# A change to a kernel

A Trainium2 kernel in raw Bass. Each change is traced through the code before it is run; then its result is given, and at the end why.

## The inputs

From the reference program:

~~~python
kernel_name = 'mk_xattn_ffn_d2_seqx_r4_4503e3'
~~~

The reference program's inputs, by name, type and shape:

~~~text
x: float32 [2, 512, 512]
ctx_2048: float32 [2, 1024, 512]
L0_ffn_gate_w: float32 [8, 512]
L0_ffn_w1: float32 [8, 512, 1024]
L0_ffn_w2: float32 [8, 1024, 512]
L0_ffn_w3: float32 [8, 512, 1024]
L1_xattn_Wq: float32 [512, 512]
L1_xattn_bq: float32 [512]
L1_xattn_Wkv: float32 [512, 1024]
L1_xattn_bkv: float32 [1024]
L1_xattn_Wp: float32 [512, 512]
L1_xattn_bp: float32 [512]
L1_ffn_w_gate: float32 [2048, 512]
L1_ffn_w_up: float32 [2048, 512]
L1_ffn_w_down: float32 [512, 2048]
L1_ffn_ln_weight: float32 [2048]
~~~

## The kernel

This version passes the check below. Parts that the changes do not touch are left out, as marked.

~~~python
from contextlib import ExitStack
import concourse.bass as bass
from concourse import mybir
F32 = mybir.dt.float32
BF16 = mybir.dt.bfloat16
F16 = mybir.dt.float16
I16 = mybir.dt.int16
I32 = mybir.dt.int32
U8 = mybir.dt.uint8
ALU = mybir.AluOpType
ACT = mybir.ActivationFunctionType
X = mybir.AxisListType.X
BYTES = {F32: 4, I32: 4, BF16: 2, F16: 2, I16: 2, U8: 1}
P = 128
B, SQ, SK, D = 2, 512, 1024, 512
H, HD = 16, 32
T = B * SQ
NT = T // P
NC = B * SK // P
KC = D // P
E, EH = 8, 1024
EC = EH // P
SLOTS = 2 * T // P + E - 1
FI = 2048
FC = FI // P
UNITS = B * H
QT, KT = SQ // P, SK // P
HALF = KT - QT
WID = [SQ if k < HALF else SQ - P * (k - HALF) for k in range(KT)]
OFF = [sum(WID[:k]) for k in range(KT)]
NP = sum(WID)
KBLK, QBLK = 4, 4
KROW = KBLK * HD
VROW = KROW + 2
QROW = QBLK * HD
K3 = 3 * HD
K2 = 2 * HD
MAGIC = 12582912.0
LN255 = 5.541263545158426
MASKED = -1.0e30
F16_UNIT = 2.0 ** -24
PBUFS, TBUFS = 6, 4
SCALE = float(HD) ** -0.5
LN_EPS, RMS_EPS = 1e-5, 1e-6
SBUFS = 3
CONSTS = 14
LN_STEPS = 3 * NT + 6
R_ASSIGNED, R_SLOTS, R_STEPS = 17, 28, 35
R_FIRST, R_GATHER, R_LAST = R_STEPS + 2 * NT, R_STEPS + 2 * NT + 8, R_STEPS + 4 * NT + 9
LAST_AT = float((SLOTS - 1) * P)
GT = NT // 2
LN_APPLIED = (LN_STEPS + 2 * GT + 6, LN_STEPS + 4 * GT + 12)
LN_BASE = (0, LN_STEPS, 2 * LN_STEPS + 6, 2 * LN_STEPS + 6 + 2 * NT)
X4_TURNS = (13, 15, 17, 19)
HIDDEN_TURNS = (24, 26)
LN_AT, RMS_AT = 8, 20
def at(u):
    return u + 1
def past(u, n):
    return not isinstance(u, int) or u >= n
def within(u, n):
    return not isinstance(u, int) or u < n
def sweep(eng, n, body, tail=1):
    for u in range(2):
        body(u, u, 0, u == 0, u == n - 1)
    pairs = max((n - 2 - tail) // 2, 0)
    if pairs:
        with eng.Fori(1, pairs + 1) as i:
            body(2 * i, 0, i, False, False)
            body(2 * i + 1, 1, i, False, False)
    for u in range(2 + 2 * pairs, n):
        body(u, u % 2, u // 2, False, u == n - 1)
def sweep4(eng, n, body):
    for u in range(4):
        body(u, u, 0, u == 0, u == n - 1)
    with eng.Fori(1, n // 4 - 1) as i:
        for a in range(4):
            body(4 * i + a, a, i, False, False)
    for u in range(n - 4, n):
        body(u, u % 4, u // 4, False, u == n - 1)
def turn_rows(pe, rows, ready, base, turned, copied, banks, ident):
    for t in range(NT):
        pe.wait_ge(ready, base + t + 1)
        if t >= 2:
            pe.wait_ge(copied, t - 1)
        for c in range(KC):
            ins = pe.transpose(banks[t % 2][:, c * P:(c + 1) * P], rows[:, t, c * P:(c + 1) * P], ident)
        ins.then_inc(turned, 1)
def program(nc, x, ctx_in, gate_w, w1, w2, w3, Wq, bq, Wkv, bkv, Wp, bp, w_gate, w_up, w_down, ln_w, out):
    with ExitStack() as stack:
        def sem(name):
            return stack.enter_context(nc.semaphore(name))
        ARENA = 207 * 1024
        arena = stack.enter_context(nc.sbuf_tensor("arena", [P, ARENA], U8))
        scores = stack.enter_context(nc.psum_tensor("scores", [P, 6 * 512], F32))
        bank4, bank5 = scores[:, 2048:2560], scores[:, 2560:3072]
        bank6 = stack.enter_context(nc.psum_tensor("bank6", [P, 512], F32))
        bank7 = stack.enter_context(nc.psum_tensor("bank7", [P, 512], F32))
        class Region:
            def __init__(self, start, end=ARENA):
                self.start, self.at, self.end = start, start, end
            def take(self, dtype, *shape):
                n = BYTES[dtype]
                for s in shape:
                    n *= s
                view = arena[:, self.at:self.at + n].bitcast(dtype)
                self.at += (n + 31) // 32 * 32
                assert self.at <= self.end, "the region is full"
                names = "abcdef"[:len(shape)]
                if len(shape) > 1:
                    sizes = {names[i]: shape[i] for i in range(len(shape))}
                    view = view.rearrange(f"p ({' '.join(names)}) -> p {' '.join(names)}", **sizes)
                return view
        kst_d = nc.dram_tensor("kst_d", (H, K3, B * SK), BF16, kind="Internal").ap()
        qst_d = nc.dram_tensor("qst_d", (H, K3, T), BF16, kind="Internal").ap()
        xs_d = nc.dram_tensor("xs_d", (SLOTS * P, D), F32, kind="Internal").ap()
        tern_d = nc.dram_tensor("tern_d", (3, P, FI * D // P), BF16, kind="Internal").ap()
        v_d = nc.dram_tensor("v_d", (NC, P, D), F32, kind="Internal").ap()
        ys_d = nc.dram_tensor("ys_d", ((SLOTS - 1) * P, D), F32, kind="Internal").ap()
# ... lines 120 to 123 left out
        svrow = keep.take(F32, D)
        idf = keep.take(F32, P)
        idb = keep.take(BF16, P)
        mask_q = keep.take(BF16, P)
# ... lines 128 to 142 left out
        X_IN = 16 * NT // 2
# ... lines 144 to 220 left out
        XT = rm.take(F32, KC, T)
# ... lines 222 to 229 left out
        WCOLS = 4 * D
# ... lines 231 to 236 left out
        WT_AT = ARENA - 2 * 2 * FI * KC
        wT = [Region(WT_AT + w * 2 * FI * KC).take(BF16, FC, KC, P) for w in range(2)]
        rq = Region(base, WT_AT)
        XT3 = rq.take(F32, KC, T)
        wp_sb = rq.take(F32, KC, D)
        bp_row = rq.take(F32, D)
        oh = rq.take(F32, NT, D)
# ... lines 244 to 275 left out
        def last_bank(t):
            return scores[:, t * 512:(t + 1) * 512] if t < 4 else (bank4, bank5, bank6, bank7)[t - 4][:, :]
# ... lines 278 to 294 left out
        def context_parts(u):
            rows = kvrow.rearrange("p b h t c -> p b h (t c)")
            view = rows[:, bass.ds(u // KT, 1), :, bass.ds((u % KT) * KROW, KBLK * HD)]
            return view.rearrange("p b h (c d) -> p (b h) c d", d=HD)
        def by_pe(n):
            return n % TBUFS == TBUFS - 1
        def p16_tile(n):
            i = n % PBUFS
            return p16[i // 2][:, i % 2]
        def pT_tile(n):
            i = n % TBUFS
            return pT[i // 2][:, i % 2]
        def pT_words(n):
            return pT_tile(n).rearrange("p c n -> p (c n)").bitcast(I32)
        def o_bank(t):
            if t in (GT, GT + 1):
                return scores[:, 1024 + (t % 2) * 512:1536 + (t % 2) * 512]
            return (bank6, bank7)[t % 2][:, :]
        def x4_bank(t):
            return ((bank4, bank5), (bank6, bank7))[t // GT][t % 2]
        w_rows = [w_gate, w_up, w_down.rearrange("o (c n) -> (o c) n", n=D)]
        def by_head(row):
            return row.rearrange("p (h d) -> p h d", h=H)
        def each(col, shape):
            return col.rearrange("p (n o) -> p n o", o=1).broadcast_to([P] + shape)
# ... lines 320 to 345 left out
        moe_added = sem("moe_added")
# ... lines 347 to 356 left out
        p_turned, pT_made = sem("p_turned"), sem("pT_made")
        av_done, a_post = sem("av_done"), sem("a_post")
        o_turned, oT_ready, o_proj, o_added = (sem(n) for n in ("o_turned", "oT_ready", "o_proj", "o_added"))
# ... lines 360 to 374 left out
        def _(sp):
            k_rows = kst_d.rearrange("h r n -> (h r) n").rearrange("(m p) n -> p m n", p=P)
            def load_ctx(u):
                if u >= 4:
                    sp.wait_ge(ctx_turned, u - 3)
                    sp.wait_ge(c1_done, u - 3)
                    sp.wait_ge(cr_done, u - 3)
                sp.dma_start(cin[u % 4], ctx_t[u]).then_inc(ctx_loaded[u % 4], 16)
            def load_pieces(u):
                if u >= 2:
                    sp.wait_ge(wpiece_done, u - 1)
                for w in range(3):
                    sp.dma_start(wpiece[u % 2][:, w], w_rows[w][u * P:(u + 1) * P, :]).then_inc(wpiece_loaded[u % 2], 16)
            def load_x(t):
                if t >= 2:
                    sp.wait_ge(ln_step, 2 * (t - 1))
                sp.dma_start(xres[:, t], x_t[:, t]).then_inc(x_loaded[t % 2], 16)
            def store_v(u):
                sp.wait_ge(vf_done, u + 1)
                sp.dma_start(v_d[u], vf[:, u % 2]).then_inc(v_stored[u % 2], 16)
            def turn_k(u):
                sp.wait_ge(krow_ready, u + 1)
                if u >= 2:
                    sp.wait_ge(kst_stored[u % 2], 16 * (u // 2))
                sp.dma_start_transpose(kTbuf[u % 2], krow[u % 2].rearrange("p h c d -> p (h c d)")).then_inc(kT_in[u % 2], 16)
# ... lines 400 to 415 left out
            def stage_turned(u):
                a, k = u % 4, u // 4
                b, h = divmod(u, H)
                if b == 0:
                    sp.wait_ge(qs_step, 4 + 2 * (h // (H // 2)))
                else:
                    sp.wait_ge(ones_set, 11)
                if u >= 4:
                    sp.wait_ge(st_done, KT * (u - 3))
                sp.dma_start_transpose(kA[a], kvrow[:, b, h].rearrange("p t c -> p (t c)")).then_inc(kq_in[a], 16)
                sp.dma_start_transpose(qA[a], qrow[:, b, h].rearrange("p t c -> p (t c)")).then_inc(kq_in[a], 16)
            def stage_copies(u):
                a, k = u % 4, u // 4
                b, h = divmod(u, H)
                sp.wait_ge(kq_in[a], 32 * (k + 1))
                sp.dma_start(kC[a][0:K2], kA[a][0:K2]).then_inc(kq_copied[a], 16)
                sp.dma_start(qC[a][0:K2], qA[a][HD:HD + K2]).then_inc(kq_copied[a], 16)
                if u >= 2:
                    sp.wait_ge(pv_done, 4 * (u - 1))
                sp.dma_start(vst[u % 2][:, :, 0:KROW], kvrow[:, b, h]).then_inc(v_in[u % 2], 16)
# ... lines 436 to 476 left out
            def load_keys(h):
                sp.dma_start(khead[h % 2][0:K3, :], kst_d[h]).then_inc(k_loaded[h % 2], 16)
            def load_queries(h):
                sp.dma_start(qhead[h % 2][0:K3, :], qst_d[h]).then_inc(k_loaded[h % 2], 16)
            sp.wait_ge(moe_added, 3 * NT)
            load_keys(0)
            load_keys(1)
            q_rows = qst_d.rearrange("h r n -> (h r) n").rearrange("(m p) n -> p m n", p=P)
            def stage_q(u):
                sp.wait_ge(kT_in[u % 2], 16 * (NC // 2 + u // 2 + 1))
                if u >= 2:
                    sp.wait_ge(q0_in[u % 2], X_IN + 16 * (u // 2))
                    sp.wait_ge(qst_stored[u % 2], 16 * (u // 2))
                sp.dma_start(qhead[0][0:K3, u * P:(u + 1) * P], qTbuf[u % 4][0:K3, 0]).then_inc(q0_in[u % 2], 16)
                sp.dma_start(q_rows[:, :, u * P:(u + 1) * P], qTbuf[u % 4]).then_inc(qst_stored[u % 2], 16)
# ... lines 492 to 505 left out
            for n in range(H * NT):
                h, t = divmod(n, NT)
                if not by_pe(n):
                    if n >= TBUFS:
                        sp.wait_ge(av_done, n - TBUFS + 1)
                    sp.wait_ge(p_ready, n + 1)
                    sp.dma_start_transpose(pT_tile(n), p16_tile(n).bitcast(F16)).then_inc(pT_in[n % TBUFS], 16)
                if t == NT - 1 and h + 2 < H:
                    sp.wait_ge(s_done, 2 * NT * (h + 1))
                    load_keys(h + 2)
                    load_queries(h + 2)
            sp.wait_ge(a_post, 3 * H)
            sp.dma_start_transpose(wdT.rearrange("p c m n -> p (c m) n"), tern_d[2]).then_inc(wT_in, 16)
            sp.dma_start(lnw, ln_w.partition_broadcast(P)).then_inc(lnw_loaded, 16)
# ... lines 520 to 524 left out
        def _(pool):
            n = 0
            def made(ins):
                nonlocal n
                ins.then_inc(consts_made, 1)
                n += 1
                pool.wait_ge(consts_made, n)
# ... lines 532 to 600 left out
            def load_chunk(g):
                w, c, a = g // 4, g % 4, g % 2
                if w < 2:
                    src = w_rows[w].rearrange("(o p) n -> p o n", p=P)[:, 4 * c:4 * c + 4]
                    pool.dma_start(wchunk[a].rearrange("p (o n) -> p o n", n=D), src).then_inc(w_in[a], 16)
                else:
                    pool.dma_start(wchunk[a], w_down[c * P:(c + 1) * P, :]).then_inc(w_in[a], 16)
            def f(ins):
                ins.then_inc(w_step, 1)
# ... lines 610 to 635 left out
            def stage_v(u, a):
                pool.tensor_copy(vhead[a], vint[:, :, bass.ds(u * HD, HD)]).then_inc(v_staged, 1)
            def make_bias(h, t):
                n = NT * h + t
                i = n % SBUFS
                pool.wait_ge(s_read, 2 * n + 2)
                pool.tensor_scalar(ebias[i], nmx[i][:, 0:1], nmx[i][:, 1:2], LN255, ALU.min, ALU.add).then_inc(bias_ready, 1)
            def bias_head(h):
                for t in range(NT):
                    make_bias(h, t)
                    if t == NT - 2 and 0 < h < H - 1:
                        pool.wait_ge(av_done, 8 * h)
                        stage_v(h + 1, (h + 1) % 2)
            pool.wait_ge(moe_added, 3 * NT)
            pool.wait_ge(v_made, 3 * NC // 4)
            stage_v(0, 0)
# ... lines 652 to 664 left out
        def _(pe):
            pe.wait_ge(consts_made, CONSTS)
            def turn_ctx(u, a, k):
                pe.wait_ge(ctx_loaded[a], 16 * (k + 1))
                if past(u, 2):
                    pe.wait_ge(ctxT_ready, at(u - 2))
                for c in range(KC):
                    ins = pe.transpose((bank6, bank4)[a % 2][:, c * P:(c + 1) * P], cin[a][:, c * P:(c + 1) * P], idf)
                ins.then_inc(ctx_turned, 1)
# ... lines 674 to 693 left out
            def smax(u, b, t, k):
                s = 1024 * (t % 2)
                if t == 0:
                    pe.wait_ge(kq_in[b], 32 * (k + 1))
                if past(u, 1) or t >= 2:
                    pe.wait_ge(max_done, QT * u + t - 1)
                q = qA[b][:, t]
                keys = kA[b].rearrange("p t n -> p (t n)")
                pe.matmul(scores[:, s:s + 512], q, keys[:, 0:512], start=True, stop=True)
                n = (t + 1) * P
                pe.matmul(scores[:, s + 512:s + 512 + n], q, keys[:, 512:512 + n], start=True, stop=False)
                pe.matmul(scores[:, s + 512 + n - P:s + 512 + n], idb, mask_q, start=False, stop=True).then_inc(smax_done, 1)
            def turn_m(u, b):
                pe.wait_ge(m_step, 2 * u + 2)
                view = bank6[:].bitcast(BF16)
                for t in range(QT):
                    ins = pe.transpose(view[K2:K2 + 2, t * P:(t + 1) * P], mparts[:, t, 0:2], idb)
                ins.then_inc(m_turned, 1)
# ... lines 712 to 784 left out
            def turn_xn(t):
                pe.wait_ge(ln_step, LN_APPLIED[t // GT] + t + 1)
                if t >= 2:
                    pe.wait_ge(xT_ready, t if t <= GT + 1 else t + 1)
                bank = (bank4, bank5)[t % 2]
                for c in range(KC):
                    ins = pe.transpose(bank[:, c * P:(c + 1) * P], xn[:, t, c * P:(c + 1) * P], idf)
                ins.then_inc(xn_turned, 1)
            def group_logits(g):
                pe.wait_ge(xT_ready, GT + 1 if g == 0 else NT + 2)
                for c in range(KC):
                    ins = pe.matmul(scores[0:E, g * 512:(g + 1) * 512], gwT[:, c], XT[:, c, g * 512:(g + 1) * 512], start=c == 0, stop=c == KC - 1)
                ins.then_inc(logits_done, 1)
            def turn_logits(g):
                pe.wait_ge(xT_ready, GT + 2 if g == 0 else NT + 3)
                for t in range(g * GT, (g + 1) * GT):
                    ins = pe.transpose(bank7[:, t * E:(t + 1) * E], lgT[0:E, t * P:(t + 1) * P], idf[0:E, 0:E])
                ins.then_inc(logits_done, 1)
            for t in range(GT):
# ... lines 804 to 818 left out
            def turn_slot(u, a, k):
                pe.wait_ge(xs_loaded[a], 16 * (k + a))
                for c in range(KC):
                    ins = pe.transpose(bank6[:, c * P:(c + 1) * P], xsin[a][:, c * P:(c + 1) * P], idf)
                ins.then_inc(xs_turned, 1)
            for t in range(NT):
# ... lines 825 to 829 left out
            pe.wait_ge(r_step, R_LAST)
            for g, bank in enumerate((bank4, bank5)):
                for t in range(4):
                    ins = pe.transpose(bank[:, t * P:(t + 1) * P], ohl[:, 4 * g + t], idf)
                ins.then_inc(oh_turned, 1)
            def slot(u, a, k, first, last):
# ... lines 836 to 846 left out
                if not last:
                    turn_slot(u + 1, 1 - a, k + a)
                for half, bank in enumerate((bank4, bank5)):
                    pe.wait_ge(h_done, 2 * u + half + 1)
                    if first:
                        pe.wait_ge(ohT_ready, half + 1)
                    for c in range(4):
                        ins = pe.transpose(bank[:, c * P:(c + 1) * P], hb[:, (4 * half + c) * P:(4 * half + c + 1) * P], idf)
                    ins.then_inc(h_turned, 1)
                pe.wait_ge(w2_loaded[a], 16 * (k + 1))
                for half, ready in enumerate((hT0_ready, hT1_ready)):
                    pe.wait_ge(ready, at(u))
                    if half == 0 and not first:
# ... lines 860 to 871 left out
            def turn_x(t):
                pe.wait_ge(x3_ready, t + 1)
                if t >= 2:
                    pe.wait_ge(x3T_ready, t - 1)
                for c in range(KC):
                    ins = pe.transpose(scores[:, (t % 2) * 512 + c * P:(t % 2) * 512 + (c + 1) * P], xn3[:, t, c * P:(c + 1) * P], idf)
                ins.then_inc(x3_turned, 1)
            def project_q(u):
                pe.wait_ge(x3T_ready, u + 1)
                if u >= 2:
                    pe.wait_ge(qf_done, u - 1)
                s = 1024 + (u % 2) * 512
                for c in range(KC):
                    ins = pe.matmul(scores[:, s:s + 512], XT3[:, c, u * P:(u + 1) * P], wq_sb[:, c, :], start=c == 0, stop=c == KC - 1)
                ins.then_inc(q_proj, 1)
            for t in range(QT):
                turn_x(t)
            pe.wait_ge(wq_loaded, 32)
            project_q(0)
            project_q(1)
            for t in range(QT, NT):
                turn_x(t)
            for u in range(2, NT):
                project_q(u)
            def a1_scores(n):
                h, t = divmod(n, NT)
                if t == 0:
                    pe.wait_ge(k_loaded[h % 2], 32 * (h // 2 + 1) - 16 * (1 - h % 2))
                if h == 0:
                    pe.wait_ge(q0_in[t % 2], X_IN + 16 * (t // 2 + 1))
                for m in (2 * n, 2 * n + 1):
                    if m >= 2:
                        pe.wait_ge(s_read, m - 1)
                    for j in range(2):
                        s = (m % 2) * 1024 + j * 512
                        ins = pe.matmul(scores[:, s:s + 512], qhead[h % 2][0:K3, t * P:(t + 1) * P], khead[h % 2][0:K3, s:s + 512], start=True, stop=True)
                    ins.then_inc(s_done, 1)
            def a1_turn(n):
                pe.wait_ge(p_ready, n + 1)
                words = p16_tile(n).bitcast(F32)
                for g, bank in enumerate((bank4, bank5)):
                    if n >= TBUFS:
                        pe.wait_ge(pT_made, 2 * (n // TBUFS) - 1 + g)
                    for c in range(4):
                        ins = pe.transpose(bank[:, c * P:(c + 1) * P], words[:, (4 * g + c) * P:(4 * g + c + 1) * P], idf)
                    ins.then_inc(p_turned, 1)
            def a1_pv(n):
                h, t = divmod(n, NT)
                bank = (bank6, bank7)[h % 2]
                if by_pe(n):
                    pe.wait_ge(pT_made, 2 * (n // TBUFS) + 2)
                    pairs = pT_tile(n).rearrange("p c n -> p (c n)").rearrange("p (m q o) -> p m o q", m=NC // 2, o=2)
                    tiles = [pairs[:, c // 2, c % 2] for c in range(NC)]
                else:
                    pe.wait_ge(pT_in[n % TBUFS], 16 * (n // TBUFS + 1))
                    tiles = [pT_tile(n)[:, c] for c in range(NC)]
                if t == 0:
                    pe.wait_ge(v_staged, h + 1)
                    if h >= 2:
                        pe.wait_ge(a_post, 3 * (h - 1))
                for c in range(NC):
                    ins = pe.matmul(bank[:, t * HD:(t + 1) * HD], tiles[c], vhead[h % 2][:, c], start=c == 0, stop=c == NC - 1)
                ins.then_inc(av_done, 1)
            pe.wait_ge(qf_done, NT)
            pe.wait_ge(h_done, 2 * SLOTS)
            for n in range(H * NT + 6):
                if n < H * NT:
                    a1_scores(n)
                if 0 <= n - 3 < H * NT and by_pe(n - 3):
                    a1_turn(n - 3)
                if 0 <= n - 6 < H * NT and by_pe(n - 6):
                    a1_pv(n - 6)
                if 0 <= n - 5 < H * NT and not by_pe(n - 5):
                    a1_pv(n - 5)
            def turn_o(t):
                if t >= 2:
                    pe.wait_ge(oT_ready, t - 1)
                else:
                    pe.wait_ge(moe_added, 3 * NT)
                bank = (bank4, bank5)[t % 2]
                for c in range(KC):
                    ins = pe.transpose(bank[:, c * P:(c + 1) * P], oh[:, t, c * P:(c + 1) * P], idf)
                ins.then_inc(o_turned, 1)
            pe.wait_ge(a_post, 3 * H)
            pe.wait_ge(s_read, 2 * H * NT)
            pe.wait_ge(wp_loaded, 32)
            turn_o(0)
            turn_o(1)
            for t in range(NT):
                if t + 2 < NT:
                    turn_o(t + 2)
                pe.wait_ge(oT_ready, at(t))
                if t in (2, 3, 6, 7):
                    pe.wait_ge(o_added, t - 1 if t < 4 else t - 3)
                for c in range(KC):
                    ins = pe.matmul(o_bank(t), XT3[:, c, t * P:(t + 1) * P], wp_sb[:, c, :], start=c == 0, stop=c == KC - 1)
                ins.then_inc(o_proj, 1)
            def turn_x4(t):
                pe.wait_ge(xq_ready, at(t))
                if t == 0:
                    pe.wait_ge(oT_ready, NT)
                elif t == GT:
                    pe.wait_ge(o_added, NT)
                if t % GT >= 2:
                    pe.wait_ge(x4T_ready, t - 1)
                view = x4_bank(t)[:].bitcast(BF16)
                for c in range(KC):
                    ins = pe.transpose(view[:, c * P:(c + 1) * P], xq4[:, t, c * P:(c + 1) * P], idb)
                ins.then_inc(x4_turned, 1)
            def gate_up(t, q):
                n = 4 * t + q
                if q == 0:
                    pe.wait_ge(x4T_ready, at(t))
                for w, bank in ((0, scores[:, (q % 2) * 512:(q % 2) * 512 + 512]), (1, (bank4, bank5)[q % 2])):
                    if w == 0 and n >= 2:
                        pe.wait_ge(fsilu_done, n - 1)
                    if w == 1 and n >= 2:
                        pe.wait_ge(fh_done, n - 1)
                    if w == 1 and n < 2:
                        pe.wait_ge(x4T_ready, GT)
                    for c in range(KC):
                        ins = pe.matmul(bank[:, 0:512].rearrange("p (o n) -> p o n", n=P), xT4[:, c, t * P:(t + 1) * P],
                                        wT[w][:, 4 * q:4 * q + 4, c, :], start=c == 0, stop=c == KC - 1)
                    ins.then_inc(gu_done, 1)
            def turn_hidden(t):
                pe.wait_ge(hq_ready, at(t))
                if t == 0:
                    pe.wait_ge(o_added, NT)
                for g in range(2):
                    if t:
                        pe.wait_ge(fhT_ready, 2 * (t - 1) + g + 1)
                    view = scores[:, 1024 + g * 512:1536 + g * 512].bitcast(BF16)
                    for c in range(8):
                        ins = pe.transpose(view[:, c * P:(c + 1) * P], hqr[t % 2][:, (8 * g + c) * P:(8 * g + c + 1) * P], idb)
                    ins.then_inc(fh_turned, 1)
# ... lines 1007 to 1009 left out
            for t in range(NT):
                for q in range(4):
                    gate_up(t, q)
                    if 4 * t + q in X4_TURNS:
                        turn_x4(GT + X4_TURNS.index(4 * t + q))
                    if 4 * t + q in HIDDEN_TURNS:
                        turn_hidden(HIDDEN_TURNS.index(4 * t + q))
            pe.wait_ge(wT_in, 48)
            for t in range(NT):
                pe.wait_ge(fhT_ready, 2 * t + 2)
                bank = (bank6, bank7)[t % 2]
                if t >= 2:
                    pe.wait_ge(fout_done, t - 1)
                else:
                    pe.wait_ge(x4T_ready, NT)
                for c in range(FC):
                    ins = pe.matmul(bank[:, :].rearrange("p (c n) -> p c n", n=P), hqT[t % 2][:, c], wdT[:, :, c, :], start=c == 0, stop=c == FC - 1)
                ins.then_inc(fdown_done, 1)
                if t + 2 < NT:
                    turn_hidden(t + 2)
        @block.scalar
        def _(act):
            act.dma_start(wkv, Wkv.rearrange("(k p) n -> p k n", p=P)).then_inc(wkv_loaded, 16)
            act.dma_start(bkv_row, bkv.partition_broadcast(P)).then_inc(wkv_loaded, 16)
            def copy_ctx(u, a):
                if past(u, 2):
                    act.wait_ge(v_proj, at(u - 2))
                act.wait_ge(ctx_turned, at(u))
                act.activation(cT[a % 2].rearrange("p c n -> p (c n)"), (bank6, bank4)[a % 2][:, :], ACT.Copy).then_inc(ctxT_ready, 1)
            def first_part(u, a, j):
                if past(u, 2):
                    act.wait_ge(kT_in[a % 2], 16 * j)
                act.wait_ge(kd_done, at(u))
                act.activation(krow[a % 2][:, :, 0], kd, ACT.Copy).then_inc(kq_done, 1)
            def second_part(u, a):
                act.wait_ge(kqr_done, at(u))
                act.activation(krow[a % 2][:, :, 1], kqr, ACT.Copy).then_inc(kq_done, 1)
            def abs_v(u):
                act.wait_ge(vf_done, u + 1)
                act.wait_ge(vam_step, u + 1)
                act.activation(vabs, vf[:, u % 2], ACT.Abs).then_inc(c2_done, 1)
            def kv_tile(u, a, k, first, last):
# ... lines 1052 to 1059 left out
                act.activation(parts[:, :, 0:3:2], cin[a].rearrange("p (h o d) -> p h o d", h=H, o=1).broadcast_to([P, H, 2, HD]),
                               ACT.Copy).then_inc(c1_done, 1)
                if not first:
                    second_part(u - 1, (a - 1) % 4)
                act.wait_ge(cr_done, at(u))
                act.activation(parts[:, :, 1], by_head(cr), ACT.Copy).then_inc(c2_done, 1)
                if last:
                    std(1)
# ... lines 1068 to 1077 left out
            def std(n):
                act.wait_ge(ln_var, n)
                act.activation(std0, ln_t[:, 0], ACT.Sqrt).then_inc(ln_std, 1)
            act.preload_act_table(ACT.Copy)
            for u in range(NC):
                kv_tile(u, u % 4, u // 4, u == 0, u == NC - 1)
# ... lines 1084 to 1088 left out
            for g in range(2):
                hs = slice(g * H // 2, (g + 1) * H // 2)
                act.activation(parts[:, :, hs, 1], rows[:, :, hs], ACT.Copy).then_inc(kq_done, 1)
            for g in range(2):
                hs = slice(g * H // 2, (g + 1) * H // 2)
                act.wait_ge(qs_step, g + 1)
                act.activation(parts[:, :, hs, 2], rest[:, :, hs], ACT.Copy).then_inc(kq_done, 1)
            for a in range(2):
                act.wait_ge(v_stored[a], 16 * (NC // 2))
            def copy_m(u, b):
                act.wait_ge(m_turned, at(u))
                act.activation(qC[b][K2:K2 + 2].rearrange("p t n -> p (t n)"), bank6[:].bitcast(BF16)[K2:K2 + 2, 0:SQ], ACT.Copy).then_inc(m_ready, 1)
            def att_unit(u, a, k, first, last):
                b = (a + 1) % 4
                for g in range(4):
                    for j in (2 * g, 2 * g + 1):
                        if j == 2 * g and not first:
                            act.wait_ge(p2_done, 4 * (u - 1) + g + 1)
                        act.wait_ge(st_done, KT * u + j + 1)
                        act.activation(eP[:, OFF[j]:OFF[j] + WID[j]], (bank4, bank5)[j % 2][:, 0:WID[j]], ACT.Exp, scale=SCALE).then_inc(exp_done, 1)
                    if not first:
                        act.wait_ge(pv_done, 4 * (u - 1) + g + 1)
# ... lines 1111 to 1113 left out
                    s, e = OFF[2 * g], OFF[2 * g + 1] + WID[2 * g + 1]
                    act.activation(p1[:, s:e], eP[:, s:e], ACT.Copy).then_inc(p1_done, 1)
            copy_m(0, 0)
            sweep4(act, UNITS, att_unit)
            def copy_rows(dst, turned, ready, banks):
                for t in range(NT):
                    act.wait_ge(turned, at(t))
                    act.activation(dst[:, :, t * P:(t + 1) * P], banks[t % 2][:].rearrange("p (c n) -> p c n", c=KC), ACT.Copy).then_inc(ready, 1)
            def turned_row(t):
                act.wait_ge(xn_turned, t + 1)
                act.activation(XT[:, :, t * P:(t + 1) * P], (bank4, bank5)[t % 2][:].rearrange("p (c n) -> p c n", c=KC), ACT.Copy).then_inc(xT_ready, 1)
            def logits_row(g):
                act.wait_ge(logits_done, 2 * g + 1)
                act.activation(lgT[0:E, g * 512:(g + 1) * 512], scores[0:E, g * 512:(g + 1) * 512], ACT.Copy).then_inc(xT_ready, 1)
            act.preload_act_table(ACT.Sqrt)
            act.wait_ge(gw_turned, 1)
            act.activation(gwT.rearrange("p c e -> p (c e)"), bank6[:, 0:KC * E], ACT.Copy).then_inc(xT_ready, 1)
            act.wait_ge(ln_var, 2)
            act.activation(std0[:, 0:GT], ln_t[:, 0, 0:GT], ACT.Sqrt).then_inc(ln_std, 1)
# ... lines 1133 to 1143 left out
            def slot(u, a, k, first, last):
# ... lines 1145 to 1149 left out
                act.wait_ge(h_turned, 2 * u + 1)
                act.activation(hT[:, 0:4].rearrange("p c n -> p (c n)"), bank4[:, :], ACT.Copy).then_inc(hT0_ready, 1)
                if past(u, 2):
                    act.wait_ge(y_stored[a], 16 * k)
                act.wait_ge(y_done, at(u))
                act.activation(yb[a], bank7[:, :], ACT.Copy).then_inc(y_ready, 1)
                if not last:
                    act.wait_ge(y_ready, at(u))
                    act.dma_start(ys_d[bass.ds(u * P, P), :], yb[a]).then_inc(y_stored[a], 16)
            act.preload_act_table(ACT.Silu)
            for g, bank in enumerate((bank4, bank5)):
                act.wait_ge(oh_turned, g + 1)
                act.activation(ohT[:, g * 512:(g + 1) * 512], bank[:, :], ACT.Copy).then_inc(ohT_ready, 1)
            sweep(act, SLOTS, slot)
            def root(n, dst, src):
                act.wait_ge(ln_var, n + 1)
                act.activation(dst, src, ACT.Sqrt).then_inc(ln_std, 1)
            def half(g):
                return slice(g * GT, (g + 1) * GT)
            act.preload_act_table(ACT.Sqrt)
            for g in range(2):
                root(3 + g, std0[:, half(g)], ln_t[:, 0, half(g)])
                act.wait_ge(q_step, 6 * (g + 1))
                for t in range(g * GT, (g + 1) * GT):
                    act.activation(xn3[:, t], xres[:, t], ACT.Identity, scale=ln_t[:, 1, t:t + 1], bias=ln_t[:, 5, t:t + 1]).then_inc(x3_ready, 1)
                for t in range(g * GT, (g + 1) * GT):
                    act.wait_ge(x3_turned, t + 1)
                    act.activation(XT3[:, :, t * P:(t + 1) * P], scores[:, (t % 2) * 512:(t % 2) * 512 + 512].rearrange("p (c n) -> p c n", c=KC), ACT.Copy).then_inc(x3T_ready, 1)
            def exp_tile(n):
                h, t = divmod(n, NT)
                if n >= PBUFS:
                    m = n - PBUFS
                    if by_pe(m):
                        act.wait_ge(p_turned, 2 * (m // TBUFS) + 2)
                    else:
                        act.wait_ge(pT_in[m % TBUFS], 16 * (m // TBUFS + 1))
                if t == 0 and h >= 2:
                    act.wait_ge(a_post, 3 * (h - 1))
                act.wait_ge(bias_ready, n + 1)
                dst, src = p16_tile(n), ssb[n % SBUFS]
                if by_pe(n):
                    dst = dst.rearrange("p (m q o) -> p m o q", q=P, o=2)
                    src = src.rearrange("p (m o q) -> p m o q", q=P, o=2)
                act.activation(dst, src, ACT.Exp, bias=ebias[n % SBUFS], scale=-1.0, accum_out=rsum[h % 2][:, t:t + 1]).then_inc(p_ready, 1)
            def copy_turned(n):
                for g, bank in enumerate((bank4, bank5)):
                    act.wait_ge(p_turned, 2 * (n // TBUFS) + g + 1)
                    if n >= TBUFS and g == 0:
                        act.wait_ge(av_done, n - TBUFS + 1)
                    act.activation(pT_words(n)[:, g * 512:(g + 1) * 512], bank.bitcast(I32), ACT.Copy).then_inc(pT_made, 1)
            act.preload_act_table(ACT.Exp)
            for a in range(2):
                act.wait_ge(kT_in[a], 16 * (NC // 2 + NT // 2))
            for n in range(H * NT + 2):
                if n < H * NT:
                    exp_tile(n)
                if n >= 2 and by_pe(n - 2):
                    copy_turned(n - 2)
            copy_rows(XT3, o_turned, oT_ready, (bank4, bank5))
            root(5, std0[:, half(0)], ln_t[:, 0, half(0)])
            def copy_x4(t):
                act.wait_ge(x4_turned, at(t))
                act.activation(xT4[:, :, t * P:(t + 1) * P], x4_bank(t)[:].bitcast(BF16)[:, 0:KC * P].rearrange("p (c n) -> p c n", c=KC),
                               ACT.Copy).then_inc(x4T_ready, 1)
            def copy_hidden(t):
                if t >= 2:
                    act.wait_ge(fdown_done, t - 1)
                for g in range(2):
                    act.wait_ge(fh_turned, 2 * t + g + 1)
                    act.activation(hqT[t % 2][:, 8 * g:8 * g + 8].rearrange("p c n -> p (c n)"),
                                   scores[:, 1024 + g * 512:1536 + g * 512].bitcast(BF16), ACT.Copy).then_inc(fhT_ready, 1)
            def square(t):
                act.wait_ge(fh_done, 4 * t + 4)
                act.activation(squares, hball[:, t], ACT.Square, accum_out=ssq[:, t:t + 1]).then_inc(fsq_done, 1)
            for t in range(GT):
                copy_x4(t)
            act.preload_act_table(ACT.Silu)
            for t in range(NT):
                for q in range(4):
                    n = 4 * t + q
                    if n - 1 in X4_TURNS:
                        copy_x4(GT + X4_TURNS.index(n - 1))
                    if n - 1 in HIDDEN_TURNS:
                        copy_hidden(HIDDEN_TURNS.index(n - 1))
                    act.wait_ge(gu_done, 2 * n + 1)
                    if n >= 4:
                        act.wait_ge(fh_done, n - 3)
                    act.activation(sgb[:, q * 512:(q + 1) * 512], scores[:, (q % 2) * 512:(q % 2) * 512 + 512], ACT.Silu, scale=gscale[:, 0, t:t + 1]).then_inc(fsilu_done, 1)
                    if n == LN_AT:
                        root(6, std0[:, half(1)], ln_t[:, 0, half(1)])
                    if n == RMS_AT:
                        root(7, std0[:, half(0)], fsm[:, 0, half(0)])
# ... lines 1242 to 1248 left out
        def _(dve):
            def rsqrt(var, std, tmp, ready, step, n):
                dve.wait_ge(ready[0], ready[1])
                for ins in (lambda: dve.reciprocal(tmp[:, 1], std),
                            lambda: dve.tensor_tensor(tmp[:, 2], var, tmp[:, 1], ALU.mult),
                            lambda: dve.tensor_tensor(tmp[:, 3], tmp[:, 2], std, ALU.add),
                            lambda: dve.reciprocal(tmp[:, 4], tmp[:, 3]),
                            lambda: dve.tensor_scalar(tmp[:, 1], tmp[:, 4], 2.0, None, ALU.mult)):
                    ins().then_inc(step, 1)
                    n += 1
                    dve.wait_ge(step, n)
                return n
            def tile_stats(j, t, more=0):
                dve.bn_stats(stats[:, t], xres[:, t]).then_inc(ln_step, 1)
                dve.wait_ge(ln_step, LN_BASE[j] + more + 2 * t + 1)
                dve.bn_aggr(mv[:, t], stats[:, t]).then_inc(ln_step, 1)
            def norm_group(dst, g):
                gs, tmp = slice(g * GT, (g + 1) * GT), ln_t[:, :, g * GT:(g + 1) * GT]
                n = LN_APPLIED[g] - 6 + g * GT
                dve.wait_ge(ln_step, n)
                dve.tensor_scalar(tmp[:, 0], mv[:, gs, 1], LN_EPS, None, ALU.add).then_inc(ln_var, 1)
                dve.wait_ge(ln_var, 2 + g)
                n = rsqrt(tmp[:, 0], std0[:, gs], tmp, (ln_std, 2 + g), ln_step, n)
                dve.scalar_tensor_tensor(tmp[:, 5], mv[:, gs, 0], -1.0, tmp[:, 1], ALU.mult, ALU.mult).then_inc(ln_step, 1)
                dve.wait_ge(ln_step, n + 1)
                for t in range(g * GT, (g + 1) * GT):
                    dve.tensor_scalar(dst[:, t], xres[:, t], ln_t[:, 1, t:t + 1], ln_t[:, 5, t:t + 1], ALU.mult, ALU.add).then_inc(ln_step, 1)
            def less_first_part(u, a):
                dve.wait_ge(kq_done, 2 * u + 1)
                dve.wait_ge(kd_done, at(u))
                dve.tensor_tensor(kqr, kd, krow[a % 2][:, :, 0], ALU.subtract).then_inc(kqr_done, 1)
            def third_part(u, a):
                dve.wait_ge(kq_done, 2 * u + 2)
                dve.wait_ge(kqr_done, at(u))
                dve.tensor_tensor(krow[a % 2][:, :, 2], kqr, krow[a % 2][:, :, 1], ALU.subtract).then_inc(krow_ready, 1)
# ... lines 1284 to 1325 left out
            def widen(u):
                dve.wait_ge(c2_done, 2 * u + 3 if u < NC - 1 else 2 * NC)
                dve.wait_ge(vam_step, u + 1)
                dve.tensor_tensor(vam, vabs, vam, ALU.max).then_inc(vam_step, 1)
# ... lines 1330 to 1361 left out
            def take_max(u, t):
                s = 1024 * (t % 2)
                dve.wait_ge(smax_done, QT * u + t + 1)
                if t == 0 and past(u, 1):
                    dve.wait_ge(m_step, 2 * u)
                dve.reduce_max(mx[:, t:t + 1], scores[:, s:s + 512 + (t + 1) * P], X).then_inc(max_done, 1)
            def split_m(u, first):
                dve.wait_ge(max_done, QT * u + QT)
                if not first:
                    dve.wait_ge(m_turned, at(u - 1))
                dve.tensor_scalar(mparts[:, :, 0], mx, -1.0, None, ALU.mult).then_inc(m_step, 1)
                dve.wait_ge(m_step, 2 * u + 1)
                dve.scalar_tensor_tensor(mparts[:, :, 1], mx, -1.0, mparts[:, :, 0], ALU.mult, ALU.subtract).then_inc(m_step, 1)
            def rest_of_p(u, g):
                s, e = OFF[2 * g], OFF[2 * g + 1] + WID[2 * g + 1]
                dve.wait_ge(p1_done, 4 * u + g + 1)
                dve.tensor_tensor(p2[:, s:e], eP[:, s:e], p1[:, s:e], ALU.subtract).then_inc(p2_done, 1)
            def finish_unit(u, first):
                dve.wait_ge(pv_done, 4 * u + 4)
                if not first:
                    dve.wait_ge(o_done, at(u - 1))
                dve.tensor_reduce(osum, bank7[:, 0:4 * 97].rearrange("p (t c) -> p t c", t=QT)[:, :, 0:K3].rearrange("p t (c d) -> p t d c", d=HD),
                                  X, ALU.add).then_inc(oread_done, 1)
                dve.reciprocal(rl, bank7[:, 96:4 * 97:97]).then_inc(oread_done, 1)
                dve.wait_ge(oread_done, 2 * u + 2)
                dve.tensor_tensor(oatt.rearrange("p b h t d -> p (b h) t d")[:, bass.ds(u, 1)].rearrange("p u t d -> p (u t) d"),
                                  osum, each(rl, [QT, HD]), ALU.mult).then_inc(o_done, 1)
# ... lines 1389 to 1424 left out
            def r(ins):
                nonlocal n
                ins.then_inc(r_step, 1)
                n += 1
                dve.wait_ge(r_step, n)
# ... lines 1430 to 1494 left out
            def copy_slot(u, a):
                dve.wait_ge(xs_turned, at(u))
                dve.tensor_copy(xsT[a].rearrange("p c n -> p (c n)"), bank6[:, :]).then_inc(xsT_ready, 1)
            def slot(u, a, k, first, last):
                for half in range(2):
                    if not first:
                        dve.wait_ge(h_turned, 2 * (u - 1) + half + 1)
                    dve.wait_ge(silu_done, 2 * u + half + 1)
                    dve.wait_ge(up_done, 4 * u + 2 * half + 2)
                    dve.tensor_tensor(hb[:, half * 512:half * 512 + 512], scores[:, 1024 + half * 512:1536 + half * 512],
                                      sg[:, half * 512:half * 512 + 512], ALU.mult).then_inc(h_done, 1)
                if not last:
                    copy_slot(u + 1, 1 - a)
                dve.wait_ge(h_turned, 2 * u + 2)
                dve.tensor_copy(hT[:, 4:8].rearrange("p c n -> p (c n)"), bank5[:, :]).then_inc(hT1_ready, 1)
            copy_slot(0, 0)
            sweep(dve, SLOTS, slot)
            for t in range(NT):
                dve.wait_ge(gathered[t // 2], 64)
                for j in range(2):
                    if j:
                        dve.wait_ge(moe_added, 2 * t + 1)
                    dve.scalar_tensor_tensor(xres[:, t], grow[2 * t + j], wm[j][:, t:t + 1], xres[:, t], ALU.mult, ALU.add).then_inc(moe_added, 1)
            n = 0
            def q(ins):
                nonlocal n
                ins.then_inc(q_step, 1)
                n += 1
                dve.wait_ge(q_step, n)
            for g in range(2):
                gs = slice(g * GT, (g + 1) * GT)
                for t in range(g * GT, (g + 1) * GT):
                    dve.wait_ge(last_done, t + 1)
                    dve.wait_ge(moe_added, 2 * NT + t)
                    dve.tensor_tensor(xres[:, t], last_bank(t), xres[:, t], ALU.add).then_inc(moe_added, 1)
                    dve.wait_ge(moe_added, 2 * NT + t + 1)
                    tile_stats(2, t)
                dve.wait_ge(ln_step, LN_BASE[2] + 2 * (g + 1) * GT)
# ... lines 1533 to 1571 left out
            def finish_head(h, a):
                bank = (bank6, bank7)[a]
                dve.wait_ge(av_done, 8 * (h + 1))
                dve.reciprocal(rrec, rsum[a]).then_inc(a_post, 1)
                dve.wait_ge(a_post, 3 * h + 1)
                dve.scalar_tensor_tensor(otmp, bank[:, 0:NT * HD].rearrange("p (t d) -> p t d", t=NT), 1.0 / F16_UNIT, each(rrec, [NT, HD]),
                                         ALU.mult, ALU.mult).then_inc(a_post, 1)
                dve.wait_ge(a_post, 3 * h + 2)
                dve.tensor_tensor(oh[:, :, bass.ds(h * HD, HD)], otmp,
                                  svrow[:, bass.ds(h * HD, HD)].rearrange("p (o d) -> p o d", o=1).broadcast_to([P, NT, HD]), ALU.mult).then_inc(a_post, 1)
            dve.wait_ge(q_step, 6 * NT + 12)
            for n in range(H * NT):
# ... lines 1584 to 1588 left out
            def add_o(t):
                dve.wait_ge(o_proj, at(t))
                dve.wait_ge(bp_added, at(t))
                dve.tensor_tensor(xres[:, t], o_bank(t), xres[:, t], ALU.add).then_inc(o_added, 1)
                dve.wait_ge(o_added, at(t))
                tile_stats(3, t)
            n = 0
            def s(ins):
                nonlocal n
                ins.then_inc(f_step, 1)
                n += 1
                dve.wait_ge(f_step, n)
            def half(g):
                return slice(g * GT, (g + 1) * GT)
            def inverse_root(var, std, tmp, gs, ready):
                dve.wait_ge(ln_std, ready + 1)
                s(dve.reciprocal(tmp[:, 1, gs], std))
                s(dve.tensor_tensor(tmp[:, 2, gs], var, tmp[:, 1, gs], ALU.mult))
                s(dve.tensor_tensor(tmp[:, 3, gs], tmp[:, 2, gs], std, ALU.add))
                s(dve.reciprocal(tmp[:, 4, gs], tmp[:, 3, gs]))
                s(dve.tensor_scalar(tmp[:, 1, gs], tmp[:, 4, gs], 2.0, None, ALU.mult))
            def norm_variance(g):
                gs = half(g)
                dve.wait_ge(ln_step, LN_BASE[3] + 2 * (g + 1) * GT)
                dve.tensor_scalar(ln_t[:, 0, gs], mv[:, gs, 1], LN_EPS, None, ALU.add).then_inc(ln_var, 1)
                dve.wait_ge(ln_var, 6 + g)
            def norm_rows(g):
                nonlocal n
                gs = half(g)
                inverse_root(ln_t[:, 0, gs], std0[:, gs], ln_t, gs, 5 + g)
                s(dve.scalar_tensor_tensor(ln_t[:, 5, gs], mv[:, gs, 0], -1.0, ln_t[:, 1, gs], ALU.mult, ALU.mult))
                for t in range(g * GT, (g + 1) * GT):
                    dve.tensor_scalar(xn4[:, t], xres[:, t], ln_t[:, 1, t:t + 1], ln_t[:, 5, t:t + 1], ALU.mult, ALU.add).then_inc(f_step, 1)
                n += GT
                dve.wait_ge(f_step, n)
            def row_scales(g):
                gs = half(g)
                s(dve.tensor_reduce(am4[:, gs], xn4[:, gs], X, ALU.max, apply_absolute_value=True))
                s(dve.tensor_scalar(sx4[:, gs], am4[:, gs], 1e-5, None, ALU.max))
                s(dve.reciprocal(sr4[:, gs], sx4[:, gs]))
                s(dve.tensor_scalar(am4[:, gs], sr4[:, gs], 127.0, None, ALU.mult))
                s(dve.tensor_scalar(sr4[:, gs], sx4[:, gs], 1.0 / 127.0, None, ALU.mult))
                for w in range(2):
                    s(dve.tensor_scalar(gscale[:, w, gs], sr4[:, gs], wst[:, 2, w:w + 1], None, ALU.mult))
            def quantize_rows(t):
                s(dve.tensor_scalar(xn4[:, t], xn4[:, t], am4[:, t:t + 1], MAGIC, ALU.mult, ALU.add))
                dve.tensor_scalar(xq4[:, t], xn4[:, t], MAGIC, None, ALU.subtract).then_inc(xq_ready, 1)
            hm = fsm[:, 6]
            def hidden_max(t):
                dve.wait_ge(fy_done, at(t))
                dve.tensor_reduce(hm[:, t:t + 1], hball[:, t], X, ALU.max, apply_absolute_value=True).then_inc(fmax_done, 1)
            def hidden_variance(g):
                gs = half(g)
                dve.wait_ge(fsq_done, (g + 1) * GT)
                dve.tensor_scalar(fsm[:, 0, gs], ssq[:, gs], 1.0 / FI, RMS_EPS, ALU.mult, ALU.add).then_inc(ln_var, 1)
                dve.wait_ge(ln_var, 8 + g)
            def hidden_scales(g):
                gs = half(g)
                inverse_root(fsm[:, 0, gs], std0[:, gs], fsm, gs, 7 + g)
                dve.wait_ge(fmax_done, (g + 1) * GT)
                s(dve.tensor_tensor(fsm[:, 7, gs], fsm[:, 1, gs], hm[:, gs], ALU.mult))
                s(dve.tensor_scalar(fsm[:, 8, gs], fsm[:, 7, gs], 1e-5, None, ALU.max))
                s(dve.reciprocal(fsm[:, 9, gs], fsm[:, 8, gs]))
                s(dve.scalar_tensor_tensor(fsm[:, 10, gs], fsm[:, 9, gs], 127.0, fsm[:, 1, gs], ALU.mult, ALU.mult))
                s(dve.tensor_scalar(fsm[:, 11, gs], fsm[:, 8, gs], 1.0 / 127.0, wst[:, 2, 2:3], ALU.mult, ALU.mult))
            def quantize_hidden(t):
                s(dve.tensor_scalar(hball[:, t], hball[:, t], fsm[:, 10, t:t + 1], MAGIC, ALU.mult, ALU.add))
                if t >= 2:
                    dve.wait_ge(fh_turned, 2 * (t - 1))
                else:
                    dve.wait_ge(x4_turned, NT)
                dve.tensor_scalar(hqr[t % 2], hball[:, t], MAGIC, None, ALU.subtract).then_inc(hq_ready, 1)
            def add_down(t):
                dve.wait_ge(fdown_done, at(t))
                dve.scalar_tensor_tensor(xres[:, t], (bank6, bank7)[t % 2][:, :], fsm[:, 11, t:t + 1], xres[:, t], ALU.mult, ALU.add).then_inc(fout_done, 1)
# ... lines 1664 to 1708 left out
_INS = ["x", "ctx_2048", "L0_ffn_gate_w", "L0_ffn_w1", "L0_ffn_w2", "L0_ffn_w3", "L1_xattn_Wq", "L1_xattn_bq", "L1_xattn_Wkv",
        "L1_xattn_bkv", "L1_xattn_Wp", "L1_xattn_bp", "L1_ffn_w_gate", "L1_ffn_w_up", "L1_ffn_w_down", "L1_ffn_ln_weight"]
def kernel(**inputs):
# ... lines 1712 to 1716 left out
    for name in _INS:
        a = np.ascontiguousarray(inputs[name])
        arrays[f"in_{name}"] = a
        args.append(nc.dram_tensor(f"in_{name}", a.shape, mybir.dt.from_np(a.dtype), kind="ExternalInput").ap())
    args.append(nc.dram_tensor("out_0", (B, SQ, D), F32, kind="ExternalOutput").ap())
# ... lines 1722 to 1724 left out
~~~

## The check

Each version is built for the chip and then run in the instruction-level simulator with its race detector on. The run must end, and the outputs must be finite and agree with the reference within bounds. A version can fail by a data race, a semaphore race, a deadlock, NaN or inf, wrong values, a read of memory that it has not written, or a refusal by the build. The simulator fills memory that was never written with NaN and refuses most reads of bytes that still belong to an earlier tile.

## Change 1, to the kernel above

~~~diff
--- before.py
+++ after.py
@@ -53,6 +53,7 @@
 LN_BASE = (0, LN_STEPS, 2 * LN_STEPS + 6, 2 * LN_STEPS + 6 + 2 * NT)
 X4_TURNS = (13, 15, 17, 19)
 HIDDEN_TURNS = (24, 26)
+O_TURNS = [NT * (4 * c + 5) + 4 for c in range(KC - 1)]
 LN_AT, RMS_AT = 8, 20
 def at(u):
     return u + 1
@@ -906,12 +907,21 @@
                         s = (m % 2) * 1024 + j * 512
                         ins = pe.matmul(scores[:, s:s + 512], qhead[h % 2][0:K3, t * P:(t + 1) * P], khead[h % 2][0:K3, s:s + 512], start=True, stop=True)
                     ins.then_inc(s_done, 1)
+            def turn_o(c):
+                pe.wait_ge(a_post, 3 * 4 * (c + 1))
+                pe.wait_ge(pT_made, 2 * min(8 * c + 10, H * NT // TBUFS))
+                for g, bank in enumerate((bank4, bank5)):
+                    for t in range(4):
+                        ins = pe.transpose(bank[:, t * P:(t + 1) * P], oh[:, 4 * g + t, c * P:(c + 1) * P], idf)
+                    ins.then_inc(o_turned, 1)
             def a1_turn(n):
                 pe.wait_ge(p_ready, n + 1)
                 words = p16_tile(n).bitcast(F32)
                 for g, bank in enumerate((bank4, bank5)):
                     if n >= TBUFS:
                         pe.wait_ge(pT_made, 2 * (n // TBUFS) - 1 + g)
+                    if n + 1 in O_TURNS:
+                        pe.wait_ge(oT_ready, 2 * O_TURNS.index(n + 1) + g + 1)
                     for c in range(4):
                         ins = pe.transpose(bank[:, c * P:(c + 1) * P], words[:, (4 * g + c) * P:(4 * g + c + 1) * P], idf)
                     ins.then_inc(p_turned, 1)
@@ -939,28 +949,17 @@
                     a1_scores(n)
                 if 0 <= n - 3 < H * NT and by_pe(n - 3):
                     a1_turn(n - 3)
+                if n in O_TURNS:
+                    turn_o(O_TURNS.index(n))
                 if 0 <= n - 6 < H * NT and by_pe(n - 6):
                     a1_pv(n - 6)
                 if 0 <= n - 5 < H * NT and not by_pe(n - 5):
                     a1_pv(n - 5)
-            def turn_o(t):
-                if t >= 2:
-                    pe.wait_ge(oT_ready, t - 1)
-                else:
-                    pe.wait_ge(moe_added, 3 * NT)
-                bank = (bank4, bank5)[t % 2]
-                for c in range(KC):
-                    ins = pe.transpose(bank[:, c * P:(c + 1) * P], oh[:, t, c * P:(c + 1) * P], idf)
-                ins.then_inc(o_turned, 1)
-            pe.wait_ge(a_post, 3 * H)
             pe.wait_ge(s_read, 2 * H * NT)
             pe.wait_ge(wp_loaded, 32)
-            turn_o(0)
-            turn_o(1)
+            turn_o(KC - 1)
             for t in range(NT):
-                if t + 2 < NT:
-                    turn_o(t + 2)
-                pe.wait_ge(oT_ready, at(t))
+                pe.wait_ge(oT_ready, 2 * KC - 1 + t // 4)
                 if t in (2, 3, 6, 7):
                     pe.wait_ge(o_added, t - 1 if t < 4 else t - 3)
                 for c in range(KC):
@@ -969,7 +968,7 @@
             def turn_x4(t):
                 pe.wait_ge(xq_ready, at(t))
                 if t == 0:
-                    pe.wait_ge(oT_ready, NT)
+                    pe.wait_ge(oT_ready, 2 * KC)
                 elif t == GT:
                     pe.wait_ge(o_added, NT)
                 if t % GT >= 2:
@@ -1200,12 +1199,18 @@
             act.preload_act_table(ACT.Exp)
             for a in range(2):
                 act.wait_ge(kT_in[a], 16 * (NC // 2 + NT // 2))
+            def copy_o(c):
+                for g, bank in enumerate((bank4, bank5)):
+                    act.wait_ge(o_turned, 2 * c + g + 1)
+                    act.activation(XT3[:, c, g * 512:(g + 1) * 512], bank, ACT.Copy).then_inc(oT_ready, 1)
             for n in range(H * NT + 2):
                 if n < H * NT:
                     exp_tile(n)
+                if n + 1 in O_TURNS:
+                    copy_o(O_TURNS.index(n + 1))
                 if n >= 2 and by_pe(n - 2):
                     copy_turned(n - 2)
-            copy_rows(XT3, o_turned, oT_ready, (bank4, bank5))
+            copy_o(KC - 1)
             root(5, std0[:, half(0)], ln_t[:, 0, half(0)])
             def copy_x4(t):
                 act.wait_ge(x4_turned, at(t))
~~~

### Trace

1. Hunks in order.
   - `O_TURNS = [NT * (4 * c + 5) + 4 for c in range(KC - 1)]` gives 44, 76, 108.
   - PE: a new `turn_o(c)` reads `oh` by column block and writes bank4/bank5, waiting on `a_post` and `pT_made`.
   - `a1_turn` gains a wait on `oT_ready`.
   - The PE head loop calls `turn_o` at those n. The old `turn_o(t)` goes, with its waits `oT_ready t - 1`, `moe_added 3 * NT` and `a_post 3 * H`. The projection waits `2 * KC - 1 + t // 4`.
   - `turn_x4(0)` waits `oT_ready` 2 * KC.
   - ACT: `copy_o(c)` replaces `copy_rows(XT3, ...)` and is placed in the exp loop and after it, writing `XT3`.

2. Is the data moved to the right place? `turn_o(c)` puts the transpose of `oh[:, 4 * g + t, c * P:(c + 1) * P]` at bank columns t*128. Then `copy_o` sends 512 columns to `XT3[:, c, g * 512:(g + 1) * 512]`. Token tile 4g+t lands at 512g+128t = (4g+t)*128, which is what the projection reads as `XT3[:, c, t * P:(t + 1) * P]`. Rows are feature c*128+p, matching `wp_sb[:, c, :]`. The operands are F32 [128,128] in SBUF into a one-bank PSUM output, and ACT reads [128,512] F32 PSUM and writes SBUF. Both are legal.

3. Are the four heads of block c finished when PE reads them? Block c holds heads 4c..4c+3, 32 columns each. `finish_head` adds 3 to `a_post` per head, the `oh` write being the third. The waits are 12, 24, 36, 48, meaning heads 0-3, 0-7, 0-11 and all. Later heads write columns 128(c+1) onwards, disjoint in bytes from block c.

4. Are bank4/bank5 free at `turn_o(0)`? `by_pe` holds at n%4==3, and `a1_turn(m)` is issued at loop trip m+3. Before trip 44 the last one is `a1_turn(39)` at trip 42. `pT_made` rises by 2 per such tile; tiles 3,7,...,39 are ten, total 20. The wait is `2 * min(8 * c + 10, 32)` = 20. For c=1 it is 36: tile 71 is the 18th, turned at 74, before 76. For c=2 it is 52: tile 103 is the 26th, turned at 106, before 108. For c=3 it is min(34,32)*2 = 64, tile 127. Every earlier ACT read of both banks is complete, so no PE-write against ACT-read collision arises in one bank, the case the PSUM page of the Trainium skill calls a hardware error.

5. Are the banks protected after `turn_o(0)`? The next writer is `a1_turn(43)` at trip 46. It has n+1=44 in `O_TURNS`, so it waits `oT_ready` 1 for bank4 and 2 for bank5, exactly the increments of `copy_o(0)`. `a1_turn(75)` waits 3, 4 and `a1_turn(107)` waits 5, 6. Within `copy_o(0)`, bank4 is read after `o_turned` 1 while PE may write bank5, a different bank. For the last block, `copy_o(3)` waits `o_turned` 7 and 8.

6. Can ACT and PE block each other? ACT trip 43 runs `exp_tile(43)`, then `copy_o(0)` waits for `o_turned` 1, made in PE trip 44. PE must get past:
   - `a1_scores(44)`, which waits `s_read` 88, the reading of tile 43;
   - `a_post` 12;
   - `pT_made` 20, made by `copy_turned(39)` in ACT trip 41, before `copy_o(0)`.
   
   `read_scores` is left out, so its own waits cannot be read. Tile 43 shares `ssb[1]` with tile 40, whose exp precedes `copy_o(0)` on ACT. `exp_tile(40)` has h=5, t=0 and itself waits `a_post` 3*4 = 12, so the `a_post` wait is met by the time ACT reaches `copy_o(0)`. No PE wait up to there names anything from exp 44 on.

7. Do the inputs of `exp_tile(43)` need PE trip 44 or later? It waits `pT_in[1]` for m=37 (16*10). SP's transpose of 37 wants `av_done` 34; PE issues pv(33) at trip 38. `bias_ready` 44 wants `s_read` 88, produced from PE trip 43. Pool's wait at tile 38 is `av_done` 32, reached at trip 37. `copy_turned(39)` needs `av_done` 36, pv(35) at trip 41, and `p_turned` 20 from trip 42. Nothing points forward. SP's key load after tile 39 wants `s_done` 80, already given.

8. Middle and late trips: c=1 pairs ACT 75 with PE 76, and `exp_tile(72)` (h=9) waits `a_post` 24, the value `turn_o(1)` needs. c=2: `exp_tile(104)` (h=13) waits 36, equal to `turn_o(2)`. For c=3, `copy_turned(127)` runs at ACT trip 129, then `copy_o(3)`, while PE waits `pT_made` 64 before it. No cycle is found.

9. Which removed waits mattered? `a_post 3 * H` returns as 3*4*4 = 48 in `turn_o(3)`, ahead of the projection writing bank6/bank7 that `finish_head` reads. `s_read` 256 and `wp_loaded` remain. `moe_added 3 * NT` covered the earlier DVE reads of the banks; `a1_turn(3)` already wrote bank4/5 in the head loop, behind `qf_done` NT and the x3 chain, which starts from `xres` rows after those additions. The old `oT_ready t - 1` bank guard has no role with one final pair.

10. Does the projection wait for enough? `oT_ready` reaches 6 in the loop, 7 after c=3 g=0, 8 after g=1. Tiles 0-3 wait 7 and tiles 4-7 wait 8; ACT increments in its FIFO order, so earlier blocks are complete. `turn_x4(0)` waits 8, the final total; the old total was also 8, as for `o_turned`. A left-out wait for the total 8 keeps its meaning.

11. Is `XT3` free during the heads? Its previous readers are the `project_q` matmuls on PE, which precede `turn_o(0)` on PE in matmul order and are followed by `qf_done` NT. Its bytes are at the start of `rq`, ahead of `wp_sb`, `bp_row` and `oh`. Where `p16`, `pT`, `ssb`, `khead` lie is in left-out lines (244 to 275). Formerly `XT3` was dead from the projection until the heads ended, so an overlay there would have been legal before and would now race with or corrupt probability tiles. The printed `rq.take` order shows no overlay, and none can be assumed.

12. Semaphore ambiguity: `oT_ready` and `pT_made` rise only on ACT, `o_turned` only on PE, `a_post` only on DVE in the printed lines. Each has a single source in order. The ACT additions are `Copy`, present in every table set by the Trainium skill's ScalarE page, so the Exp table needs no switch.

13. Weighing: bank handover, counts, layout and the cross-engine order all close. The riskiest new access is `copy_o` writing `XT3` while heads still run; the preceding `q_proj` readers are ordered, but the placement of neighbours is unseen. Bank reuse is closed by `pe.wait_ge(oT_ready, 2 * O_TURNS.index(n + 1) + g + 1)`. The forecast is a pass, with a hidden overlay of `XT3` as the remaining danger, which would show as a data race.

Verdict before the run: it passes the check (chance of passing: 77 in 100).

### Result

The version passed the check. It also gave the right result on a Trainium2 chip.

## Why change 1 passed

A near version failed with a data race:

~~~text
PsumBankConflict: PSUM bank conflict (core 0): PE WRITE(scores) and the earlier Activation READ(scores) both use PSUM bank 4, partitions 0-31, and nothing orders them: the earlier instruction is Activation instruction #776 and engine PE is only synchronized with Activation instructions through #774.
Prior Instruction I-9402 : ACT Activation wait:S[av_done]>=36 out=[dt.int32@arena_set+43264:[[52992, 128], [1, 512]]] in=[dt.int32@scores_set+2048:[[3072, 128], [1, 512]], 0, 1, 0] func=ActivationFunctionType.Copy  update:S[pT_made]++1
[cut]
~~~

From that version to this one:

~~~diff
--- before.py
+++ after.py
@@ -910,5 +910,5 @@
             def turn_o(c):
                 pe.wait_ge(a_post, 3 * 4 * (c + 1))
-                pe.wait_ge(pT_made, 2 * min(8 * c + 9, H * NT // TBUFS))
+                pe.wait_ge(pT_made, 2 * min(8 * c + 10, H * NT // TBUFS))
                 for g, bank in enumerate((bank4, bank5)):
                     for t in range(4):
~~~

The place that the message names is the first use of `bank4` and `bank5` by `turn_o` inside the head loop. `a1_turn(39)` fills both at PE trip 42, and ACT empties them in `copy_turned(39)`. PE reaches `turn_o(0)` at trip 44. Tile 39 is the tenth `by_pe` tile, so its two copies bring `pT_made` to 20, and `pe.wait_ge(pT_made, 2 * min(8 * c + 10, H * NT // TBUFS))` waits for exactly 20.

With `8 * c + 9` the wait is 18, which tile 35 already satisfies. The message fits: the ACT read of bank 4 carries `av_done>=36`, the wait of `copy_turned(39)` with g = 0 (39 - 4 + 1), and PE was synchronized with ACT only through #774, short of #776. The rule is the message's own, and the PSUM page agrees: two engines in one bank and quadrant must be ordered.

For c = 1 and 2 the wait is 36 and 52, tiles 71 and 103. For c = 3 it is 64, tile 127. In the other direction, `a1_turn(43)` waits for `oT_ready` 1 and 2 before it overwrites what `copy_o(0)` reads. Before the change, PE's own wait for `pT_made` 64, ahead of tile 127's product in the head loop, protected the banks: the old `turn_o` came after that loop.

The trace in hindsight. The forecast was right. Step 4 decided it: it counted ten turned tiles before trip 44 and matched them to `pT_made` 20, the very count the near version misses by one tile. Step 5 closed the reverse handover with `oT_ready` 1 and 2. Steps 6 and 7 could not read `read_scores`, and step 11 left the placement of `p16`, `pT`, `ssb` and `khead` against `XT3` open because those lines are left out. The simulator pass shows no reported race or stall there in this build, and the chip run gave the right result. The printed lines alone do not prove the placement.

To carry over. When work that borrows PSUM banks is moved into a pipelined loop, count which tile last filled each bank before that trip and check that the wait covers the other engine's final read of it, as well as the wait that guards the next refill.
